# A change to a kernel

A Trainium2 kernel in raw Bass. Each change is traced through the code before it is run; then its result is given, and at the end why.

## The inputs

From the reference program:

~~~python
kernel_name = 'mk_metaformer_d1_conv_nchw512_r4_ecfa96'
~~~

The reference program's inputs, by name, type and shape:

~~~text
x: float32 [4, 128, 16, 16]
L0_conv_norm_g: float32 [128]
L0_conv_norm_b: float32 [128]
L0_conv_in_proj_w: float32 [128, 32]
L0_conv_conv_w: float32 [64, 4]
L0_conv_conv_b: float32 [64]
L0_conv_x_proj_w: float32 [34, 64]
L0_conv_dt_proj_w: float32 [64, 2]
L0_conv_dt_proj_b: float32 [64]
L0_conv_A_log: float32 [64, 16]
L0_conv_D_param: float32 [64]
L0_conv_out_proj_w: float32 [32, 64]
L0_conv_proj_w: float32 [128, 128]
L0_conv_proj_b: float32 [128]
L0_conv_skip_scale: float32 [1]
L0_ffn_router_w: float32 [16, 128]
L0_ffn_gate_w: float32 [16, 128, 256]
L0_ffn_up_w: float32 [16, 128, 256]
L0_ffn_down_w: float32 [16, 256, 128]
~~~

## The kernel

This version passes the check below.

~~~python
from contextlib import ExitStack
import numpy as np
import concourse.bass as bass
from concourse import mybir
P = 128
BATCH, C, T = 4, 128, 256
CHUNKS, DM, DI = 4, 32, 64
PAIRS = CHUNKS // 2
NS = 16
RANK = 2
TAPS = 4
E, F = 16, 256
FH = F // P
HALVES = 2
N = BATCH * T // HALVES
GROUPS = HALVES * PAIRS
DTK = 2 * RANK + 1
LN2 = float(np.log(2.0))
LOG1P = (2.00000001, 0.66666317, 0.40024839, 0.27961494, 0.28174741)
BLK = N // P
EPS_IN, EPS = 1e-6, 1e-5
WCH = 2
CHUNKS_W = 2 * E // WCH
SCAN0, SCAN1 = 0, PAIRS * NS
STEPS = GROUPS * NS
POOL0 = 3 * NS
LEAD_END = POOL0 + 2
SCAN_SLOTS = 14
STAGES = 8
ACT_ROUNDS = 4
BACK_STEP = SCAN1 + 1
LAST_RESTS = 4
WARM_STEPS = 8
BACK_PE = {1: 1, 2: 2, 3: 3, 6: 5, 7: 6, 8: 7, 11: 9, 13: 11}
BACK_ACT = {3: 3, 4: 4, 8: 7, 9: 8, 11: 9, 12: 10, 14: 12}
BACK_DVE = {0: 0, 1: 1, 2: 2, 5: 4, 6: 5, 7: 6, 10: 8, 11: 9, 12: 10, 14: 12}
LATE = (3, 7, 11)
ITEMS = 13
F32, F32R, U32 = mybir.dt.float32, mybir.dt.float32r, mybir.dt.uint32
ALU, ACT = mybir.AluOpType, mybir.ActivationFunctionType
COLS = {}
_at = 0
for _name, _width in (("norm_g", 1), ("norm_b", 1), ("proj_b", 1), ("skip", 1), ("conv_w", TAPS), ("conv_b", 1),
                      ("D", 1), ("A_log", NS), ("in_x", P), ("in_z", P), ("bc", P), ("dt_in", 2 * RANK),
                      ("dt_out", P), ("out", 2 * DM), ("proj", P), ("router", E)):
    COLS[_name] = (_at, _at + _width)
    _at += _width
NPACK = _at
def build(nc, x, params, gate_w, up_w, down_w, out):
    with ExitStack() as ctx:
        def sb(name, shape, dt=F32):
            return ctx.enter_context(nc.sbuf_tensor(name, shape, dt))
        bank = [ctx.enter_context(nc.psum_tensor(f"bank{i}", [P, N], F32)) for i in range(8)]
        STATE_SUM = (7, 6, 6)
        BACK = ((4, 5), (2, 3))
        YSUM, SPREAD = 6, 7
        GATE, UP = (4, 0), (5, 1)
        def b_bank(k):
            return (2, 1)[k % 2] if k < LEAD_END else 2
        def c_bank(k):
            return (3, 0)[k % 2] if k < LEAD_END else 3
        def dt_bank(gr):
            return 3 + gr if gr else 0
        def before(bank_of, k):
            return max((j + 1 for j in range(k) if bank_of(j) == bank_of(k)), default=0)
        X = sb("X", [P, HALVES, N])
        par = sb("par", [P, NPACK])
        W_hi = [sb("Wg_hi", [P, E, F], F32R), sb("Wu_hi", [P, E, F], F32R)]
        W_lo = [sb("Wg_lo", [P, E, F], F32R), sb("Wu_lo", [P, E, F], F32R)]
        Wd = sb("Wd", [P, E, FH, C])
        mean_w = sb("mean_w", [P, P])
        cst = sb("cst", [P, 5])
        ident = sb("ident", [P, P])
        iota_e = sb("iota_e", [P, BLK, E])
        sel = sb("sel", [P, NS, P], F32R)
        sel_e = sb("sel_e", [P // 2, E], F32R)
        A = sb("A", [P, NS])
        xm = sb("xm", [P, HALVES, N])
        sq = sb("sq", [P, HALVES, N])
        chk = sb("chk", [P, HALVES, N])
        xc = sb("xc", [P, GROUPS, N])
        zs = sb("zs", [P, GROUPS, N])
        dt = sb("dt", [P, GROUPS, N])
        y = sb("y", [P, GROUPS, N])
        top = sb("top", [P, BLK, 8])
        topi = sb("topi", [P, BLK, 8], U32)
        topf = sb("topf", [P, BLK, 2])
        w01 = sb("w01", [P, BLK, 2])
        e1 = sb("e1", [P, BLK, 1])
        cpad = sb("cpad", [P, BLK, P // 2])
        CE = sb("CE", [P // 2, HALVES, N], F32R)
        tn_hi = sb("tn_hi", [P, HALVES, N], F32R)
        tn_lo = sb("tn_lo", [P, HALVES, N], F32R)
        xs_hi = sb("xs_hi", [P, 2, N], F32R)
        xs_lo = sb("xs_lo", [P, 2, N], F32R)
        with ExitStack() as scan_ctx:
            def scan_sb(name, shape, dt=F32):
                return scan_ctx.enter_context(nc.sbuf_tensor(name, shape, dt))
            ring = scan_sb("ring", [P, 5 * 3, N])
            dtx = scan_sb("dtx", [P, GROUPS, N])
            BC = scan_sb("BC", [P, GROUPS, N], F32R)
        u, Bs, h, hc, dA = (ring[:, 3 * i:3 * i + 3] for i in range(5))
        Wd_hi = sb("Wd_hi", [P, E, FH, C], F32R)
        Wd_lo = sb("Wd_lo", [P, E, FH, C], F32R)
        hid_hi = sb("hid_hi", [P, 3, N], F32R)
        hid_lo = sb("hid_lo", [P, 3, N], F32R)
        xs = xc[:, 0, :]
        th = dt[:, 0:FH]
        hid = (y[:, 0:FH], zs[:, 0:FH])
        var_in_w = xc[:, 0, 0:P]
        unit = xc[:, 1, 0:32]
        L = [chk[:, hb, 0:BLK * E].rearrange("p (b e) -> p b e", e=E) for hb in range(HALVES)]
        oh = [chk[:, hb, BLK * E:3 * BLK * E].rearrange("p (j b e) -> p j b e", j=2, e=E) for hb in range(HALVES)]
        tn = xm
        dtr = ring[0:DTK, 5:5 + GROUPS]
        lr = y
        lw = dtx
        stages = [ring[:, 9 + i] for i in range(4)] + [b[:, hb] for b in (sq, xm) for hb in range(HALVES)]
        def stage(c):
            return stages[c % STAGES].rearrange("p (e f) -> p e f", f=F)
        def weight_chunk(c):
            return c * WCH // E, slice(c * WCH % E, c * WCH % E + WCH)
        eps_in, eps, zero, mln2, rest_row = (cst[:, i:i + 1] for i in range(5))
        def p(name):
            a, b = COLS[name]
            return par[:, a:b]
        names = ("x_in0 x_in1 par_in wd_in const0 const1 ident_r sel0 sel1 sel_r sele_r A_r cen_r sq_r mean_r "
                 "var_r ln_r rstd_r norm_r chk_r xi_r z_r tap0_r conv_r xc_r zs_r bc_r dtraw_r dtr_r dtp_r bch_r "
                 "bcl_r abs_r lz_r lw_r lq_r lp_r dt_r dtx_r pB pC Bs_r dA_r u_r scan_r hc_r red_r acc_r yg_r y_r "
                 "op_r y2_r y3_r pj_r x1_r tn_r tnh_r tnl_r lg_r L_r top_r topi_r topf_r dif_r ex_r sum_r w0_r "
                 "w1_r eq_r ow_r ce_r tr_r ceh_r cel_r ceb_r xs_r xsh_r xsl_r g_r up_r th_r m_r hid_r yd_r res_r "
                 "out_d w_hi w_hi2 w_lo wd_hi wd_lo hidh_r hidl_r rest0").split() + [f"w_in{c}" for c in range(CHUNKS_W)]
        S = {n: ctx.enter_context(nc.semaphore(n)) for n in names}
        def acc_count(k):
            return sum(1 for i in range(POOL0, k) if i % NS)
        step_at = {t * SCAN_SLOTS // (STEPS - LEAD_END): LEAD_END + t for t in range(STEPS - LEAD_END)}
        step_at[SCAN_SLOTS] = STEPS
        def beside(slot):
            return step_at.get(slot)
        def down_in_parts(slot):
            return FH * E <= slot < FH * (HALVES * E - 1)
        def down_chunk(slot):
            i = slot - SCAN_SLOTS - 3
            return i if i in range(E // 2) else None
        def back_item(slot):
            i = slot - SCAN_SLOTS - 1
            return i if i in range(ITEMS) and slot < FH * E else None
        block = ctx.enter_context(nc.Block())
        @block.sync
        def _(sp):
            for hb in range(HALVES):
                sp.dma_start(X[:, hb, :].rearrange("p (b t) -> p b t", t=T),
                             x[2 * hb:2 * hb + 2].rearrange("b c t -> c b t")).then_inc(S[f"x_in{hb}"], 16)
            for c in range(CHUNKS_W):
                if c >= STAGES:
                    sp.wait_ge(S["w_lo"], c - STAGES + 1)
                elif c >= STAGES - HALVES:
                    sp.wait_ge(S["chk_r"], c - (STAGES - HALVES) + 1)
                elif c >= STAGES - 2 * HALVES:
                    sp.wait_ge(S["norm_r"], c - (STAGES - 2 * HALVES) + 1)
                w, es = weight_chunk(c)
                sp.dma_start(stage(c), (gate_w, up_w)[w][es].rearrange("e h f -> h e f"))\
                    .then_inc(S[f"w_in{c}"], 16)
                if c == STAGES - 1:
                    sp.dma_start(Wd[:], down_w.rearrange("e (f p) h -> p e f h", p=P)).then_inc(S["wd_in"], 16)
            for hb in range(HALVES):
                sp.wait_ge(S["res_r"], hb + 1)
                sp.dma_start(out[2 * hb:2 * hb + 2].rearrange("b c t -> c b t"),
                             X[:, hb, :].rearrange("p (b t) -> p b t", t=T)).then_inc(S["out_d"], 16)
            sp.wait_ge(S["out_d"], 16 * HALVES)
        @block.gpsimd
        def _(pool):
            g = nc.gpsimd
            g.memset(mean_w[:], 1.0 / C).then_inc(S["const0"], 1)
            g.memset(var_in_w, (1.0 + EPS) / C).then_inc(S["const0"], 1)
            for i, value in enumerate((EPS_IN * EPS, EPS, 0.0, -LN2)):
                g.memset(cst[:, i:i + 1], value).then_inc(S["const0"], 1)
            g.memset(rest_row, 0.0).then_inc(S["rest0"], 1)
            for row in (32, 96):
                pool.wait_ge(S["rest0"], 1 + row // 96)
                g.memset(cst[row:row + 32, 4:5], -1.0).then_inc(S["rest0"], 1)
            pool.wait_ge(S["rest0"], 3)
            g.memset(unit, 0.0).then_inc(S["sel0"], 1)
            pool.wait_ge(S["sel0"], 1)
            for q in range(4):
                v = unit[32 * q:32 * q + 32, :]
                g.affine_select(out=v, in_=v, compare_op=ALU.not_equal, fill=1.0, base=0,
                                pattern=[[-1, 32]], channel_multiplier=1).then_inc(S["sel1"], 1)
            pool.wait_ge(S["sel1"], 4)
            g.memset(dtr, 1.0).then_inc(S["const1"], 1)
            g.memset(cpad[:], 0.0).then_inc(S["const1"], 1)
            g.iota(iota_e[:], pattern=[[0, BLK], [1, E]], base=0, channel_multiplier=0,
                   allow_small_or_imprecise_dtypes=True).then_inc(S["const1"], 1)
            g.memset(ident[:], 0.0).then_inc(S["sel0"], 1)
            pool.wait_ge(S["sel0"], 2)
            g.affine_select(out=ident[:], in_=ident[:], compare_op=ALU.not_equal, fill=1.0, base=0,
                            pattern=[[-1, P]], channel_multiplier=1).then_inc(S["ident_r"], 1)
            def split_rest(c):
                if c < ACT_ROUNDS:
                    pool.wait_ge(S["w_hi"], c + 1)
                else:
                    pool.wait_ge(S["w_hi2"], c - ACT_ROUNDS + 1)
                w, es = weight_chunk(c)
                g.tensor_tensor(W_lo[w][:, es], stage(c), W_hi[w][:, es].bitcast(F32), ALU.subtract)\
                    .then_inc(S["w_lo"], 1)
            for c in range(CHUNKS_W - LAST_RESTS):
                split_rest(c)
            def scan_source(gr):
                pool.wait_ge(S["dt_r"], gr + 1)
                g.tensor_tensor(dtx[:, gr, :], dt[:, gr, :], xc[:, gr, :], ALU.mult).then_inc(S["dtx_r"], 1)
            def scan_input(k):
                pool.wait_ge(S["Bs_r"], k + 1)
                if k >= 3:
                    pool.wait_ge(S["scan_r"], 2 * (k - 2))
                g.tensor_tensor(u[:, k % 3], dtx[:, k // NS, :], Bs[:, k % 3], ALU.mult).then_inc(S["u_r"], 1)
            def add_state(k):
                if k > POOL0:
                    pool.wait_ge(S["hc_r"], k + 1)
                    pool.wait_ge(S["acc_r"], acc_count(k))
                    g.tensor_tensor(y[:, k // NS, :], y[:, k // NS, :], hc[:, k % 3], ALU.add).then_inc(S["acc_r"], 1)
            def split_scaled(k):
                pool.wait_ge(S["xsh_r"], k + 1)
                if k >= 2:
                    pool.wait_ge(S["up_r"], FH * (k - 1))
                g.tensor_tensor(xs_lo[:, k % 2, :], xs, xs_hi[:, k % 2, :].bitcast(F32), ALU.subtract)\
                    .then_inc(S["xsl_r"], 1)
            scan_source(0)
            for k in range(SCAN0, LEAD_END + 1):
                if k % NS == 0:
                    pool.wait_ge(S["dtx_r"], k // NS + 1)
                scan_input(k)
                if k % 6 == 2 and k // 6 in range(1, GROUPS):
                    scan_source(k // 6)
                if k - 2 in range(LAST_RESTS):
                    split_rest(CHUNKS_W - LAST_RESTS + k - 2)
                add_state(k - 2)
            split_scaled(0)
            for slot in range(FH * E):
                k = beside(slot)
                if k is not None and k + 1 < STEPS:
                    scan_input(k + 1)
                if slot % FH == 0:
                    split_scaled(slot // FH + 1)
                if k is not None:
                    add_state(k - 1)
                c = down_chunk(slot)
                if c is not None:
                    pool.wait_ge(S["wd_hi"], c + 1)
                    es = slice(2 * c, 2 * c + 2)
                    g.tensor_tensor(Wd_lo[:, es], Wd[:, es], Wd_hi[:, es].bitcast(F32), ALU.subtract)\
                        .then_inc(S["wd_lo"], 1)
            def split_hidden(k, f):
                pool.wait_ge(S["hidh_r"], FH * (k - E) + f + 1)
                i = (FH * k + f) % 3
                g.tensor_tensor(hid_lo[:, i], hid[k % 2][:, f, :], hid_hi[:, i].bitcast(F32),
                                ALU.subtract).then_inc(S["hidl_r"], 1)
            for k in range(E, HALVES * E):
                for f in range(FH):
                    slot = FH * k + f
                    if down_in_parts(slot - 1):
                        split_hidden((slot - 1) // FH, (slot - 1) % FH)
                    if f == 0 and k + 1 < HALVES * E:
                        split_scaled(k + 1)
        @block.scalar
        def _(act):
            a = nc.scalar
            act.dma_start(par[:], params).then_inc(S["par_in"], 16)
            a.preload_act_table_set("natural_log_exp_and_others")
            act.wait_ge(S["par_in"], 16)
            act.wait_ge(S["const0"], 6)
            a.activation(A[:], p("A_log"), ACT.Exp, bias=zero).then_inc(S["A_r"], 1)
            def square(hb, n):
                act.wait_ge(S["cen_r"], n + 1)
                a.activation(sq[:, hb, :], xm[:, hb, :], ACT.Square, bias=zero).then_inc(S["sq_r"], 1)
            def inverse_std(hb, n, b, bias):
                act.wait_ge(S["var_r"], n + 1)
                a.activation(sq[:, hb, :], bank[b][:], ACT.Ln, bias=bias).then_inc(S["ln_r"], 1)
                act.wait_ge(S["ln_r"], n + 1)
                a.activation(sq[:, hb, :], sq[:, hb, :], ACT.Exp, scale=-0.5, bias=zero).then_inc(S["rstd_r"], 1)
            def round_weights(c):
                act.wait_ge(S[f"w_in{c}"], 16)
                w, es = weight_chunk(c)
                a.activation(W_hi[w][:, es], stage(c), ACT.Copy).then_inc(S["w_hi"], 1)
            for hb in range(HALVES):
                square(hb, hb)
            for hb in range(HALVES):
                inverse_std(hb, hb, 2 + hb, eps_in)
            a.preload_act_table_set("silu_and_others")
            def copy_rank(gr):
                act.wait_ge(S["dtraw_r"], gr + 1)
                a.activation(dtr[0:2 * RANK, gr, :], bank[gr][0:2 * RANK, :], ACT.Copy).then_inc(S["dtr_r"], 1)
            def round_bc(gr):
                act.wait_ge(S["bc_r"], gr + 1)
                a.activation(BC[:, gr, :], bank[4 + gr][:], ACT.Copy).then_inc(S["bch_r"], 1)
            def magnitude(gr):
                act.wait_ge(S["dtp_r"], gr + 1)
                a.activation(dt[:, gr, :], bank[dt_bank(gr)][:], ACT.Abs, bias=zero).then_inc(S["abs_r"], 1)
            def softplus_z(gr):
                act.wait_ge(S["abs_r"], gr + 1)
                a.activation(dt[:, gr, :], dt[:, gr, :], ACT.Sigmoid, scale=-1.0, bias=mln2).then_inc(S["lz_r"], 1)
            def gate_z(gr):
                act.wait_ge(S["z_r"], gr + 1)
                a.activation(zs[:, gr, :], bank[gr][:], ACT.Silu, bias=zero).then_inc(S["zs_r"], 1)
            def present_tap(gr):
                act.wait_ge(S["xi_r"], gr + 1)
                cw = COLS["conv_w"][0] + TAPS - 1
                a.activation(y[:, gr, :], bank[4 + gr][:], ACT.Copy, scale=par[:, cw:cw + 1]).then_inc(S["tap0_r"], 1)
            def convolved(gr):
                hb, q = divmod(gr, PAIRS)
                act.wait_ge(S["conv_r"], (TAPS - 1) * PAIRS * hb + (TAPS - 2) * PAIRS + q + 1)
                a.activation(xc[:, gr, :], y[:, gr, :], ACT.Silu, bias=p("conv_b")).then_inc(S["xc_r"], 1)
            for c in (0, 1):
                round_weights(c)
            for gr in (0, 1):
                present_tap(gr)
            for gr in (0, 1):
                gate_z(gr)
            for c in (2, 3):
                round_weights(c)
            for gr in (2, 3):
                present_tap(gr)
            for gr in (0, 1):
                convolved(gr)
            for gr in (2, 3):
                gate_z(gr)
            act.wait_ge(S["const1"], 3)
            for gr in (0, 1):
                copy_rank(gr)
                round_bc(gr)
            for gr in (2, 3):
                convolved(gr)
            for gr in (0, 1):
                magnitude(gr)
            a.preload_act_table_set("sigmoid_and_others")
            softplus_z(0)
            softplus_z(1)
            for gr in (2, 3):
                copy_rank(gr)
                round_bc(gr)
            for gr in (2, 3):
                magnitude(gr)
            def copy_b(k):
                act.wait_ge(S["pB"], k + 1)
                if k >= 3:
                    act.wait_ge(S["u_r"], k - 2)
                a.activation(Bs[:, k % 3], bank[b_bank(k)][:], ACT.Copy).then_inc(S["Bs_r"], 1)
            def decay(k):
                if k >= 3:
                    act.wait_ge(S["scan_r"], 2 * (k - 2))
                s = k % NS
                a.activation(dA[:, k % 3], dt[:, k // NS, :], ACT.Exp, scale=A[:, s:s + 1], bias=zero)\
                    .then_inc(S["dA_r"], 1)
            def scan_step(k):
                if k + 2 < STEPS:
                    decay(k + 2)
                if k + 3 < STEPS:
                    copy_b(k + 3)
            for gr in (2, 3):
                softplus_z(gr)
            for k in range(3):
                copy_b(k)
            a.preload_act_table_set("natural_log_exp_and_others")
            act.wait_ge(S["A_r"], 2)
            act.wait_ge(S["w_lo"], CHUNKS_W - LAST_RESTS)
            act.wait_ge(S["dt_r"], 1)
            for k in range(2):
                decay(k)
            for k in range(SCAN0, SCAN1):
                if (k + 2) % NS == 0:
                    act.wait_ge(S["dt_r"], (k + 2) // NS + 1)
                scan_step(k)
            def back(hb, i):
                bk = BACK[hb]
                if i == 3:
                    square(hb, HALVES + 2 * hb)
                if i in (4, 8) and hb:
                    a.preload_act_table_set("natural_log_exp_and_others")
                if i == 4:
                    inverse_std(hb, HALVES + 2 * hb, bk[0], eps)
                if i == 7:
                    square(hb, HALVES + 2 * hb + 1)
                if i == 8:
                    inverse_std(hb, HALVES + 2 * hb + 1, bk[1], eps)
                if i in (4, 8) and hb:
                    a.preload_act_table_set("exp_and_others")
                if i == 9:
                    act.wait_ge(S["tn_r"], hb + 1)
                    a.activation(tn_hi[:, hb, :], tn[:, hb, :], ACT.Copy).then_inc(S["tnh_r"], 1)
                if i == 10:
                    act.wait_ge(S["dif_r"], hb + 1)
                    a.activation(e1[:], e1[:], ACT.Exp, bias=zero).then_inc(S["ex_r"], 1)
                if i == 12:
                    act.wait_ge(S["tr_r"], BLK * (hb + 1))
                    a.activation(CE[:, hb, :], bank[bk[1]][0:64, :], ACT.Copy).then_inc(S["ceh_r"], 1)
            def round_scaled(k):
                act.wait_ge(S["xs_r"], k + 1)
                if k >= 2:
                    act.wait_ge(S["up_r"], FH * (k - 1))
                a.activation(xs_hi[:, k % 2, :], xs, ACT.Copy).then_inc(S["xsh_r"], 1)
            def round_hidden(k, f):
                act.wait_ge(S["hid_r"], FH * k + f + 1)
                slot = FH * k + f
                if slot >= FH * E + 3:
                    act.wait_ge(S["yd_r"], slot - 2)
                a.activation(hid_hi[:, slot % 3], hid[k % 2][:, f, :], ACT.Copy).then_inc(S["hidh_r"], 1)
            def gate_tanh(k, f):
                act.wait_ge(S["g_r"], FH * k + f + 1)
                if k:
                    act.wait_ge(S["hid_r"], FH * (k - 1) + f + 1)
                a.activation(th[:, f, :], bank[GATE[f]][:], ACT.Tanh, scale=0.5, bias=zero).then_inc(S["th_r"], 1)
            for k in range(SCAN1, LEAD_END):
                back(0, BACK_ACT.get(k - BACK_STEP))
                if k == LEAD_END - 1:
                    round_scaled(0)
                scan_step(k)
            a.preload_act_table_set("exp_and_others")
            for k in range(HALVES * E):
                for f in range(FH):
                    gate_tanh(k, f)
                    j = beside(FH * k + f)
                    if j is not None and j < STEPS:
                        scan_step(j)
                    back(1, back_item(FH * k + f))
                    if down_in_parts(FH * k + f - 1):
                        round_hidden((FH * k + f - 1) // FH, (FH * k + f - 1) % FH)
                    if f == 0 and k + 1 < HALVES * E:
                        round_scaled(k + 1)
                    c = down_chunk(FH * k + f)
                    if c is not None:
                        act.wait_ge(S["acc_r"], acc_count(STEPS))
                        a.activation(Wd_hi[:, 2 * c:2 * c + 2], Wd[:, 2 * c:2 * c + 2], ACT.Copy)\
                            .then_inc(S["wd_hi"], 1)
        @block.vector
        def _(dve):
            v = nc.vector
            def centre(hb, n, b, src):
                dve.wait_ge(S["mean_r"], n + 1)
                v.tensor_tensor(xm[:, hb, :], src, bank[b][:], ALU.subtract).then_inc(S["cen_r"], 1)
            def scale(hb, n, name="norm_r"):
                dve.wait_ge(S["rstd_r"], n + 1)
                v.tensor_tensor(xm[:, hb, :], xm[:, hb, :], sq[:, hb, :], ALU.mult).then_inc(S[name], 1)
            for hb in range(HALVES):
                centre(hb, hb, hb, X[:, hb, :])
            dve.wait_ge(S["sel1"], 4)
            v.tensor_copy(sel[:].rearrange("r s (j d) -> r s j d", j=2),
                          unit.rearrange("r (j s o) -> r s j o", j=2, o=1).broadcast_to([P, NS, 2, DI]))\
                .then_inc(S["sel_r"], 1)
            v.tensor_scalar(sel_e[:], unit[0:64, 0:E], 0.5, None, ALU.mult).then_inc(S["sele_r"], 1)
            dve.wait_ge(S["A_r"], 1)
            v.tensor_scalar(A[:], A[:], -1.0, None, ALU.mult).then_inc(S["A_r"], 1)
            for hb in range(HALVES):
                scale(hb, hb)
            dve.wait_ge(S["par_in"], 16)
            for hb in range(HALVES):
                dve.wait_ge(S["norm_r"], hb + 1)
                v.tensor_scalar(chk[:, hb, :], xm[:, hb, :], p("norm_g"), p("norm_b"), ALU.mult, ALU.add)\
                    .then_inc(S["chk_r"], 1)
            cw = COLS["conv_w"][0]
            for hb in range(HALVES):
                for tap in range(1, TAPS):
                    for gr in range(PAIRS * hb, PAIRS * (hb + 1)):
                        w = par[:, cw + TAPS - 1 - tap:cw + TAPS - tap]
                        src = bank[4 + gr][:].rearrange("p (b t) -> p b t", t=T)[:, :, 0:T - tap]
                        dst = y[:, gr, :].rearrange("p (b t) -> p b t", t=T)[:, :, tap:T]
                        if tap == 1:
                            dve.wait_ge(S["tap0_r"], gr + 1)
                        else:
                            dve.wait_ge(S["conv_r"], ((TAPS - 1) * hb + tap - 2) * PAIRS + gr % PAIRS + 1)
                        v.scalar_tensor_tensor(dst, src, w, dst, ALU.mult, ALU.add).then_inc(S["conv_r"], 1)
            def bc_rest(gr):
                dve.wait_ge(S["bch_r"], gr + 1)
                v.scalar_tensor_tensor(BC[:, gr, :], BC[:, gr, :].bitcast(F32), rest_row, bank[4 + gr][:],
                                       ALU.mult, ALU.add).then_inc(S["bcl_r"], 1)
            def square_z(gr):
                dve.wait_ge(S["lz_r"], gr + 1)
                v.tensor_tensor(lw[:, gr, :], dt[:, gr, :], dt[:, gr, :], ALU.mult).then_inc(S["lw_r"], 1)
            def softplus(gr, i):
                if i == 0:
                    dve.wait_ge(S["lw_r"], gr + 1)
                    v.tensor_scalar(lr[:, gr, :], lw[:, gr, :], LOG1P[4], LOG1P[3], ALU.mult, ALU.add)\
                        .then_inc(S["lq_r"], 1)
                elif i < 4:
                    dve.wait_ge(S["lq_r"], 4 * gr + i)
                    v.scalar_tensor_tensor(lr[:, gr, :], lr[:, gr, :], 0.0 if i == 1 else LOG1P[4 - i], lw[:, gr, :],
                                           ALU.add, ALU.mult).then_inc(S["lq_r"], 1)
                elif i == 4:
                    dve.wait_ge(S["lq_r"], 4 * gr + 4)
                    v.scalar_tensor_tensor(lr[:, gr, :], lr[:, gr, :], LOG1P[0], dt[:, gr, :], ALU.add, ALU.mult)\
                        .then_inc(S["lp_r"], 1)
                else:
                    dve.wait_ge(S["lp_r"], gr + 1)
                    v.scalar_tensor_tensor(dt[:, gr, :], bank[dt_bank(gr)][:], 0.0, lr[:, gr, :], ALU.max, ALU.add)\
                        .then_inc(S["dt_r"], 1)
            dve.wait_ge(S["rest0"], 3)
            def round_weights(c):
                dve.wait_ge(S[f"w_in{c}"], 16)
                w, es = weight_chunk(c)
                v.tensor_copy(W_hi[w][:, es], stage(c)).then_inc(S["w_hi2"], 1)
            bc_rest(0)
            for c in range(ACT_ROUNDS, ACT_ROUNDS + 4):
                round_weights(c)
            bc_rest(1)
            for c in range(ACT_ROUNDS + 4, CHUNKS_W - LAST_RESTS):
                round_weights(c)
            square_z(0)
            for i in range(6):
                softplus(0, i)
                if i == 2:
                    bc_rest(2)
            bc_rest(3)
            for c in range(CHUNKS_W - LAST_RESTS, CHUNKS_W):
                round_weights(c)
            for gr in range(1, GROUPS):
                square_z(gr)
            dve.wait_ge(S["w_lo"], CHUNKS_W - LAST_RESTS)
            def scan(k):
                dve.wait_ge(S["dA_r"], k + 1)
                dve.wait_ge(S["u_r"], k + 1)
                if k >= 3:
                    dve.wait_ge(S["hc_r"], k - 2)
                for b in range(2):
                    t = slice(b * T, (b + 1) * T)
                    v.tensor_tensor_scan(h[:, k % 3, t], dA[:, k % 3, t], u[:, k % 3, t], 0.0,
                                         ALU.mult, ALU.add).then_inc(S["scan_r"], 1)
            def weigh(k):
                dve.wait_ge(S["pC"], k + 1)
                dve.wait_ge(S["scan_r"], 2 * (k + 1))
                if k >= 3:
                    dve.wait_ge(S["red_r"], min(k - 2, POOL0))
                if k - 3 > POOL0:
                    dve.wait_ge(S["acc_r"], acc_count(k - 2))
                dst = y[:, k // NS, :] if k == POOL0 else hc[:, k % 3]
                v.tensor_tensor(dst, h[:, k % 3], bank[c_bank(k)][:], ALU.mult).then_inc(S["hc_r"], 1)
            def finish_group(gr):
                if gr < GROUPS - 1:
                    dve.wait_ge(S["red_r"], NS * (gr + 1))
                    total = bank[STATE_SUM[gr]][:]
                else:
                    dve.wait_ge(S["acc_r"], acc_count(STEPS))
                    total = y[:, gr, :]
                v.scalar_tensor_tensor(y[:, gr, :], xc[:, gr, :], p("D"), total, ALU.mult, ALU.add)\
                    .then_inc(S["yg_r"], 1)
                dve.wait_ge(S["yg_r"], gr + 1)
                v.tensor_tensor(y[:, gr, :], y[:, gr, :], zs[:, gr, :], ALU.mult).then_inc(S["y_r"], 1)
            def back(hb, i):
                bk = BACK[hb]
                if i == 0:
                    finish_group(PAIRS * hb + 1)
                if i == 1:
                    dve.wait_ge(S["op_r"], hb + 1)
                    v.scalar_tensor_tensor(chk[:, hb, :], chk[:, hb, :], p("skip"), bank[bk[0]][:], ALU.mult, ALU.add)\
                        .then_inc(S["y2_r"], 1)
                if i == 2:
                    dve.wait_ge(S["w_lo"], CHUNKS_W)
                    centre(hb, HALVES + 2 * hb, bk[1], chk[:, hb, :])
                if i == 4:
                    scale(hb, HALVES + 2 * hb)
                    dve.wait_ge(S["norm_r"], HALVES + hb + 1)
                    v.tensor_scalar(chk[:, hb, :], xm[:, hb, :], p("norm_g"), p("norm_b"), ALU.mult, ALU.add)\
                        .then_inc(S["y3_r"], 1)
                if i == 5:
                    dve.wait_ge(S["pj_r"], hb + 1)
                    v.scalar_tensor_tensor(X[:, hb, :], bank[bk[1]][:], p("proj_b"), X[:, hb, :], ALU.add, ALU.add)\
                        .then_inc(S["x1_r"], 1)
                if i == 6:
                    centre(hb, HALVES + 2 * hb + 1, bk[0], X[:, hb, :])
                if i == 8:
                    scale(hb, HALVES + 2 * hb + 1, "tn_r")
                if i == 9:
                    dve.wait_ge(S["tnh_r"], hb + 1)
                    v.tensor_tensor(tn_lo[:, hb, :], tn[:, hb, :], tn_hi[:, hb, :].bitcast(F32), ALU.subtract)\
                        .then_inc(S["tnl_r"], 1)
                if i == 9:
                    dve.wait_ge(S["lg_r"], hb + 1)
                    v.tensor_copy(L[hb].rearrange("p b e -> p (b e)"), bank[bk[0]][:, 0:BLK * E]).then_inc(S["L_r"], 1)
                    dve.wait_ge(S["L_r"], hb + 1)
                    for b in range(BLK):
                        v.max(top[:, b, :], L[hb][:, b, :]).then_inc(S["top_r"], 1)
                    for b in range(BLK):
                        dve.wait_ge(S["top_r"], BLK * hb + b + 1)
                        v.max_index(topi[:, b, :], top[:, b, :], L[hb][:, b, :]).then_inc(S["topi_r"], 1)
                    v.tensor_tensor(e1[:], top[:, :, 1:2], top[:, :, 0:1], ALU.subtract).then_inc(S["dif_r"], 1)
                    dve.wait_ge(S["topi_r"], BLK * (hb + 1))
                    v.tensor_copy(topf[:], topi[:, :, 0:2]).then_inc(S["topf_r"], 1)
                if i == 10:
                    dve.wait_ge(S["topf_r"], hb + 1)
                    for j in range(2):
                        v.tensor_tensor(oh[hb][:, j], iota_e[:], topf[:, :, j:j + 1].broadcast_to([P, BLK, E]),
                                        ALU.is_equal).then_inc(S["eq_r"], 1)
                    dve.wait_ge(S["ex_r"], hb + 1)
                    v.tensor_scalar(w01[:, :, 0:1], e1[:], 1.0, None, ALU.add).then_inc(S["sum_r"], 1)
                    dve.wait_ge(S["sum_r"], hb + 1)
                    v.reciprocal(w01[:, :, 0:1], w01[:, :, 0:1]).then_inc(S["w0_r"], 1)
                    dve.wait_ge(S["w0_r"], hb + 1)
                    v.tensor_tensor(w01[:, :, 1:2], e1[:], w01[:, :, 0:1], ALU.mult).then_inc(S["w1_r"], 1)
                    dve.wait_ge(S["w1_r"], hb + 1)
                    for j in range(2):
                        dve.wait_ge(S["eq_r"], 2 * hb + j + 1)
                        w = w01[:, :, j:j + 1].broadcast_to([P, BLK, E])
                        v.tensor_tensor(oh[hb][:, j], oh[hb][:, j], w, ALU.mult).then_inc(S["ow_r"], 1)
                    dve.wait_ge(S["ow_r"], 2 * hb + 2)
                    for part in range(2):
                        v.tensor_tensor(cpad[:, :, 32 * part:32 * part + E], oh[hb][:, 0], oh[hb][:, 1], ALU.add)\
                            .then_inc(S["ce_r"], 1)
                if i == 12:
                    dve.wait_ge(S["ceh_r"], hb + 1)
                    v.tensor_tensor(CE[32:64, hb, :], bank[bk[1]][32:64, :], CE[32:64, hb, :].bitcast(F32),
                                    ALU.subtract).then_inc(S["cel_r"], 1)
            def scale_tokens(k):
                dve.wait_ge(S["ceb_r"], k + 1)
                if k:
                    dve.wait_ge(S["xsl_r"], k)
                v.tensor_tensor(xs, tn[:, k // E, :], bank[SPREAD][:], ALU.mult).then_inc(S["xs_r"], 1)
            def gate(k, f):
                dve.wait_ge(S["th_r"], FH * k + f + 1)
                v.scalar_tensor_tensor(th[:, f, :], th[:, f, :], 1.0, bank[GATE[f]][:], ALU.add, ALU.mult)\
                    .then_inc(S["m_r"], 1)
            def result(hb):
                dve.wait_ge(S["yd_r"], (hb + 1) * E * FH)
                v.tensor_tensor(X[:, hb, :], X[:, hb, :], bank[YSUM][:], ALU.add).then_inc(S["res_r"], 1)
            def hidden(k, f):
                dve.wait_ge(S["up_r"], FH * k + f + 1)
                dve.wait_ge(S["m_r"], FH * k + f + 1)
                if k >= E + 2:
                    dve.wait_ge(S["hidl_r"], FH * (k - 2 - E) + f + 1)
                elif k >= 2:
                    dve.wait_ge(S["yd_r"], FH * (k - 2) + f + 1)
                v.tensor_tensor(hid[k % 2][:, f, :], th[:, f, :], bank[UP[f]][:], ALU.mult).then_inc(S["hid_r"], 1)
            for k in range(SCAN0, SCAN1):
                scan(k)
                if k:
                    weigh(k - 1)
                if k // 6 + 1 < GROUPS:
                    softplus(k // 6 + 1, k % 6)
                if k == NS + 3:
                    finish_group(0)
            for k in range(SCAN1, LEAD_END):
                scan(k)
                weigh(k - 1)
                back(0, BACK_DVE.get(k - BACK_STEP))
                if k == LEAD_END - 2:
                    scale_tokens(0)
            weigh(LEAD_END - 1)
            for k in range(HALVES * E):
                for f in range(FH):
                    if f == 0 and k + 1 < HALVES * E:
                        scale_tokens(k + 1)
                    gate(k, f)
                    j = beside(FH * k + f)
                    if j is not None and j < STEPS:
                        scan(j)
                    hidden(k, f)
                    if j is not None and j > LEAD_END:
                        weigh(j - 1)
                    back(1, back_item(FH * k + f))
                    if k == 0 and f == 0:
                        finish_group(2)
                if k == E:
                    result(0)
            result(1)
        @block.tensor
        def _(pe):
            t = nc.tensor
            pe.wait_ge(S["const0"], 2)
            def mm(o, w, r, name, start=True, stop=True):
                return t.matmul(o, w, r, start=start, stop=stop).then_inc(S[name], 1)
            def mean(b, src):
                mm(bank[b][:], mean_w[:], src, "mean_r")
            def variance(hb, n, b, w):
                pe.wait_ge(S["sq_r"], n + 1)
                mm(bank[b][:], w, sq[:, hb, :], "var_r")
            def keep_warm(count, b=7):
                for _ in range(count):
                    t.matmul(bank[b][:, 0:P], mean_w[:], mean_w[:], start=True, stop=True)
            keep_warm(8)
            for hb in range(HALVES):
                pe.wait_ge(S[f"x_in{hb}"], 16)
                mean(hb, X[:, hb, :])
            for hb in range(HALVES):
                variance(hb, hb, 2 + hb, var_in_w)
            keep_warm(12)
            pe.wait_ge(S["par_in"], 16)
            for hb in range(HALVES):
                pe.wait_ge(S["chk_r"], hb + 1)
                for q in range(PAIRS):
                    rows = slice(64 * q, 64 * q + 64)
                    mm(bank[4 + 2 * hb + q][:], p("in_x")[rows], chk[rows, hb, :], "xi_r")
                if hb == 0:
                    pe.wait_ge(S["cen_r"], HALVES)
                    pe.wait_ge(S["ln_r"], HALVES)
                for q in range(PAIRS):
                    rows = slice(64 * q, 64 * q + 64)
                    mm(bank[2 * hb + q][:], p("in_z")[rows], chk[rows, hb, :], "z_r")
            def project_dt(gr):
                pe.wait_ge(S["dtr_r"], gr + 1)
                if gr:
                    pe.wait_ge(S["bcl_r"], gr)
                mm(bank[dt_bank(gr)][:], p("dt_out")[0:DTK], dtr[:, gr, :], "dtp_r")
            for hb in range(HALVES):
                for gr in range(PAIRS * hb, PAIRS * (hb + 1)):
                    pe.wait_ge(S["xc_r"], gr + 1)
                    pe.wait_ge(S["zs_r"], gr + 1)
                    mm(bank[gr][0:2 * RANK, :], p("dt_in"), xc[:, gr, :], "dtraw_r")
                    mm(bank[4 + gr][:], p("bc"), xc[:, gr, :], "bc_r")
                for gr in range(PAIRS * hb, PAIRS * (hb + 1)):
                    project_dt(gr)
            pe.wait_ge(S["sel_r"], 1)
            pe.wait_ge(S["ident_r"], 1)
            pe.wait_ge(S["bcl_r"], 1)
            def sum_state(k):
                gr, s = divmod(k, NS)
                if k == 2 * NS:
                    pe.wait_ge(S["yg_r"], 2)
                elif k == NS:
                    pe.wait_ge(S["dt_r"], GROUPS)
                pe.wait_ge(S["hc_r"], k + 1)
                mm(bank[STATE_SUM[gr]][:], ident[:], hc[:, k % 3], "red_r", s == 0, s == NS - 1)
            def spread_b(k, idle=0):
                if before(b_bank, k):
                    pe.wait_ge(S["Bs_r"], before(b_bank, k))
                keep_warm(idle, b_bank(k))
                mm(bank[b_bank(k)][:], sel[0:64, k % NS, :], BC[0:64, k // NS, :], "pB")
            def spread_c(k):
                if before(c_bank, k):
                    pe.wait_ge(S["hc_r"], before(c_bank, k))
                mm(bank[c_bank(k)][:], sel[64:128, k % NS, :], BC[64:128, k // NS, :], "pC")
            pe.wait_ge(S["sele_r"], 1)
            for k in range(3):
                spread_b(k)
            spread_c(0)
            pe.wait_ge(S["bcl_r"], GROUPS)
            keep_warm(8)
            pe.wait_ge(S["dt_r"], 1)
            for k in range(SCAN0, SCAN1):
                spread_b(k + 3, 2 if k < WARM_STEPS else 0)
                if k >= 2:
                    sum_state(k - 2)
                if k + 1 < SCAN1:
                    spread_c(k + 1)
            def back(hb, i):
                bk = BACK[hb]
                if i == 1:
                    for q in range(PAIRS):
                        pe.wait_ge(S["y_r"], 2 * hb + q + 1)
                        o = t.matmul(bank[bk[0]][64 * q:64 * q + 64, :], p("out"), y[:, 2 * hb + q, :],
                                     start=True, stop=True)
                    o.then_inc(S["op_r"], 1)
                if i == 2:
                    pe.wait_ge(S["y2_r"], hb + 1)
                    mean(bk[1], chk[:, hb, :])
                if i == 3:
                    variance(hb, HALVES + 2 * hb, bk[0], mean_w[:])
                if i == 5:
                    pe.wait_ge(S["y3_r"], hb + 1)
                    mm(bank[bk[1]][:], p("proj"), chk[:, hb, :], "pj_r")
                if i == 6:
                    pe.wait_ge(S["x1_r"], hb + 1)
                    mean(bk[0], X[:, hb, :])
                if i == 7:
                    variance(hb, HALVES + 2 * hb + 1, bk[1], mean_w[:])
                if i == 9:
                    pe.wait_ge(S["tn_r"], hb + 1)
                    for b in range(BLK):
                        o = t.matmul(bank[bk[0]][:, b * E:(b + 1) * E], tn[:, hb, b * P:(b + 1) * P], p("router"),
                                     start=True, stop=True)
                    o.then_inc(S["lg_r"], 1)
                if i == 11:
                    pe.wait_ge(S["ce_r"], 2 * (hb + 1))
                    for b in range(BLK):
                        t.transpose(bank[bk[1]][0:64, b * P:(b + 1) * P], cpad[:, b, :], ident[:])\
                            .then_inc(S["tr_r"], 1)
            def spread_gate(k):
                pe.wait_ge(S["cel_r"], k // E + 1)
                if k:
                    pe.wait_ge(S["xs_r"], k)
                mm(bank[SPREAD][:], sel_e[:, k % E:k % E + 1].broadcast_to([P // 2, P]), CE[:, k // E, :], "ceb_r")
            def product(b, w_hi, w_lo, hi, lo, name, first=True, last=True):
                t.matmul(bank[b][:], w_hi, hi, start=first, stop=False)
                t.matmul(bank[b][:], w_hi, lo, start=False, stop=False)
                mm(bank[b][:], w_lo, hi, name, False, last)
            def project(b, w, k, f, hi, lo, name):
                ws = slice(f * P, (f + 1) * P)
                product(b, W_hi[w][:, k % E, ws], W_lo[w][:, k % E, ws], hi, lo, name)
            def down(k, f):
                e = k % E
                if down_in_parts(FH * k + f):
                    pe.wait_ge(S["hidl_r"], FH * (k - E) + f + 1)
                else:
                    pe.wait_ge(S["hid_r"], FH * k + f + 1)
                i = (FH * k + f) % 3
                first, last = e == 0 and f == 0, e == E - 1 and f == FH - 1
                if first:
                    if k:
                        pe.wait_ge(S["res_r"], k // E)
                        pe.wait_ge(S["wd_lo"], E // 2)
                    else:
                        pe.wait_ge(S["yg_r"], 3)
                if not down_in_parts(FH * k + f):
                    mm(bank[YSUM][:], Wd[:, e, f, :], hid[k % 2][:, f, :], "yd_r", first, last)
                else:
                    product(YSUM, Wd_hi[:, e, f, :], Wd_lo[:, e, f, :], hid_hi[:, i], hid_lo[:, i], "yd_r", first, last)
            for k in range(SCAN1, LEAD_END):
                if k == LEAD_END - 2:
                    spread_gate(0)
                spread_b(k + 3)
                spread_c(k)
                if k - 2 < POOL0:
                    sum_state(k - 2)
                back(0, BACK_PE.get(k - BACK_STEP))
            for k in range(LEAD_END - 2, POOL0):
                sum_state(k)
            pe.wait_ge(S["wd_in"], 16)
            pe.wait_ge(S["w_lo"], CHUNKS_W)
            for k in range(HALVES * E):
                hb = k // E
                for f in range(FH):
                    slot = FH * k + f
                    if f == 0:
                        if k + 1 < HALVES * E:
                            spread_gate(k + 1)
                        pe.wait_ge(S["tnl_r"], hb + 1)
                    if slot == 1:
                        pe.wait_ge(S["hc_r"], LEAD_END)
                        pe.wait_ge(S["Bs_r"], LEAD_END)
                    if slot >= FH:
                        pe.wait_ge(S["m_r"], slot - 1)
                    project(GATE[f], 0, k, f, tn_hi[:, hb, :], tn_lo[:, hb, :], "g_r")
                    if back_item(slot - 1) in LATE:
                        back(1, back_item(slot - 1))
                    j = beside(slot)
                    if j is not None and j + 3 < STEPS:
                        spread_b(j + 3)
                    if f == 0:
                        pe.wait_ge(S["xsl_r"], k + 1)
                    if slot >= FH:
                        pe.wait_ge(S["hid_r"], slot - 1)
                    project(UP[f], 1, k, f, xs_hi[:, k % 2, :], xs_lo[:, k % 2, :], "up_r")
                    if 1 <= k <= E:
                        down(k - 1, f)
                    elif slot - 3 >= FH * E:
                        down((slot - 3) // FH, (slot - 3) % FH)
                    if j is not None and j > LEAD_END:
                        spread_c(j - 1)
                    if back_item(slot) not in LATE:
                        back(1, back_item(slot))
            for slot in range(FH * HALVES * E - 3, FH * HALVES * E):
                down(slot // FH, slot % FH)
def kernel(**inputs):
    import concourse.bacc as bacc
    from concourse.bass_utils import run_bass_kernel_spmd as run
    a = {k.removeprefix("L0_"): np.asarray(v) for k, v in inputs.items()}
    par = np.zeros((P, NPACK), np.float32)
    def put(name, m, row=0, col=0):
        c0 = COLS[name][0] + col
        par[row:row + m.shape[0], c0:c0 + m.shape[1]] = m
    put("norm_g", a["conv_norm_g"][:, None])
    put("norm_b", a["conv_norm_b"][:, None])
    put("proj_b", a["conv_proj_b"][:, None])
    put("skip", np.broadcast_to(a["conv_skip_scale"][:, None], (P, 1)))
    put("proj", a["conv_proj_w"].T)
    put("router", a["ffn_router_w"].T)
    for j in range(2):
        for name, key in (("conv_b", "conv_conv_b"), ("D", "conv_D_param")):
            put(name, a[key][:, None], DI * j)
        put("conv_w", a["conv_conv_w"], DI * j)
        put("A_log", a["conv_A_log"], DI * j)
        put("dt_in", a["conv_x_proj_w"].T[:, 0:RANK], DI * j, RANK * j)
        put("dt_out", a["conv_dt_proj_w"].T, RANK * j, DI * j)
        put("dt_out", a["conv_dt_proj_b"][None, :], 2 * RANK, DI * j)
        put("out", a["conv_out_proj_w"].T, DI * j, DM * j)
        for part in range(2):
            for i in range(2):
                rows = a["conv_x_proj_w"].T[:, RANK + NS * i:RANK + NS * (i + 1)]
                put("bc", rows, DI * j, 64 * i + 32 * part + NS * j)
    for q in range(CHUNKS):
        put("in_x", a["conv_in_proj_w"].T[:, 0:DI], DM * q, DI * (q % 2))
        put("in_z", a["conv_in_proj_w"].T[:, DI:2 * DI], DM * q, DI * (q % 2))
    arrays = {"x": np.ascontiguousarray(a["x"].reshape(BATCH, C, T)), "params": par, "gate_w": a["ffn_gate_w"],
              "up_w": a["ffn_up_w"], "down_w": a["ffn_down_w"]}
    nc = bacc.Bacc("TRN2", target_bir_lowering=False, num_devices=1)
    args = [nc.dram_tensor(k, v.shape, F32, kind="ExternalInput").ap() for k, v in arrays.items()]
    out = nc.dram_tensor("out", (BATCH, C, T), F32, kind="ExternalOutput").ap()
    build(nc, *args, out)
    r = run(nc, [arrays], core_ids=[0])
    return r.results[0]["out"].reshape(BATCH, C, 16, 16)
~~~

## The check

Each version is built for the chip and then run in the instruction-level simulator with its race detector on. The run must end, and the outputs must be finite and agree with the reference within bounds. A version can fail by a data race, a semaphore race, a deadlock, NaN or inf, wrong values, a read of memory that it has not written, or a refusal by the build. The simulator fills memory that was never written with NaN and refuses most reads of bytes that still belong to an earlier tile.

## Change 1, to the kernel above

~~~diff
--- before.py
+++ after.py
@@ -27,7 +27,7 @@
 LEAD_END = POOL0 + 2
 SCAN_SLOTS = 14
 STAGES = 8
-ACT_ROUNDS = 4
+ACT_ROUNDS = 5
 BACK_STEP = SCAN1 + 1
 LAST_RESTS = 4
 WARM_STEPS = 8
~~~

### Trace

1. The diff has one hunk: `ACT_ROUNDS` goes from 4 to 5. The name is used in `split_rest` on gpsimd (the choice between `w_hi` and `w_hi2`, and the offset into `w_hi2`), and in two DVE loops, `range(ACT_ROUNDS, ACT_ROUNDS + 4)` and `range(ACT_ROUNDS + 4, CHUNKS_W - LAST_RESTS)`. The buffers touched are `W_hi`, `W_lo` and the staging slots. No shape, bank or allocation changes.

2. Constants: `CHUNKS_W = 2 * E // WCH` = 32 // 2 = 16, `LAST_RESTS` = 4, `STAGES` = 8. `weight_chunk(4)` gives w = 8 // 16 = 0 and experts 8 and 9 of the gate weights.

3. DVE loops by hand. Formerly they covered 4..7, 8..11 and 12..15. Now they cover 5..8, 9..11 and 12..15. DVE issues 11 rounds in total, the first for chunk 5, and `w_hi2` can reach at most 11. Chunk 4 is no longer rounded on DVE.

4. Does ACT take chunk 4 over? Its rounds are `for c in (0, 1): round_weights(c)` and `for c in (2, 3): round_weights(c)`. These are literal tuples that do not mention `ACT_ROUNDS`. The only increment of `w_hi` in the listing is in that ACT `round_weights`, `.then_inc(S["w_hi"], 1)`. Four calls leave `w_hi` at 4 for good. So no instruction writes `W_hi[0][:, 8:10]`.

5. gpsimd runs `for c in range(CHUNKS_W - LAST_RESTS): split_rest(c)`, that is c = 0..11.
   - c = 0: `c < ACT_ROUNDS`, wait `w_hi >= 1`, met.
   - c = 3: wait `w_hi >= 4`, met after the last ACT round; `w_lo` becomes 4.
   - c = 4: 4 < 5, wait `w_hi >= 5`. By step 4 the final value is 4, so this wait can never be met.
   - c = 5 would wait `w_hi2 >= 1`, which pairs correctly with DVE's first round, but it is behind c = 4 in the same stream.

   Might another path raise `w_hi`? DVE increments `w_hi2`, a different semaphore; the DMAs increment `w_in{c}`. None does.

6. What follows from the stuck gpsimd stream? `w_lo` stays at 4. SP waits `S["w_lo"], c - STAGES + 1`: chunks 8, 9, 10 and 11 need 1, 2, 3 and 4 and are loaded; chunk 12 needs 5 and SP stops there. The output DMAs come after it and never issue.

7. DVE: rounding chunks 5..11 waits `w_in5`..`w_in11`, all of which arrive. `bc_rest(0)`, `bc_rest(1)`, the softplus of group 0, `bc_rest(2)` and `bc_rest(3)` wait only on ACT and PE work and proceed. Then `round_weights(12)` waits `w_in12 >= 16`, which SP never issues, so DVE halts.

8. ACT reaches `act.wait_ge(S["w_lo"], CHUNKS_W - LAST_RESTS)`, needing 12 against 4, and halts. PE passes `dt_r >= 1`, then `spread_b(3)` needs `Bs_r` from `copy_b(0)`, which ACT issued before its stop. `spread_c(1)` has its own bank, but by k = 1 `spread_b(4)` waits `Bs_r >= 3`, met, and k = 2 needs `sum_state(0)` with `hc_r >= 1`, which DVE never gives. Every engine ends waiting.

9. Does a fault come before the hang? Chunk 8 is now rounded before `bc_rest(1)`. Stage slot 0 is `ring[:, 9]`, refilled only after `w_lo >= 1`, and gpsimd's subtraction for chunk 0 waited for ACT's read of that slot through `w_hi >= 1`. DVE reads chunk 8 after `w_in8 >= 16`, full completion, which the Trainium skill says in its DMA page means all data landed. That access is ordered. Could moving chunk 8 ahead of `bc_rest(1)` close a cycle of its own? Chunk 8 needs gpsimd's chunk 0, which needs ACT's first round; that precedes any use of `bcl_r` by group 1, so no cycle forms there.

10. Could the unwritten `W_hi` for chunk 4 be read first as NaN? Its gpsimd reader sits after the unmet wait, and its PE reader is past `pe.wait_ge(S["w_lo"], CHUNKS_W)`, needing 16. Neither is reached. The operands of the executed instructions stay legal, and nothing grows in space.

11. Weighing: the unmet `w_hi >= 5` is certain on every schedule and precedes the unwritten read of `W_hi` for experts 8 and 9. The forecast is that the run stops with gpsimd at `split_rest(4)` and the other engines queued behind it: a deadlock.

Verdict before the run: it deadlocks (chance of passing: 1 in 100).

### Result

The version deadlocked.

~~~text
DeadlockException: Deadlock detected!
simulate(): machine quiescent with 58 timeline(s) still parked — deadlock:
  core 0 I-134: parked on SemWait { wait: SyncWait { sync_type: semaphore, id: 186, ant_name: Some("w_hi"), wait_mode: sem_ge_imm, wait_value: Some(5), wait_reg: None }, receive_overhead_ns: 35 }
  core 0 I-1489: parked on SemWait { wait: SyncWait { sync_type: semaphore, id: 206, ant_name: Some("w_in12"), wait_mode: sem_ge_imm, wait_value: Some(16), wait_reg: None }, receive_overhead_ns: 7 }
[cut]
~~~

## Trying a fix

Steps 4 and 5 found it: I-134 is parked on `w_hi` for 5, and I-1489 on `w_in12` for 16, as in step 7. The rest is cut. ACT must round chunk 4, since `ACT_ROUNDS = 5` assigns it there; its second literal tuple should follow the constant.

~~~diff
--- before.py
+++ after.py
@@ -316,5 +316,5 @@
             for gr in (0, 1):
                 gate_z(gr)
-            for c in (2, 3):
+            for c in range(2, ACT_ROUNDS):
                 round_weights(c)
             for gr in (2, 3):
~~~

ACT now raises `w_hi` to 5 and writes `W_hi[0][:, 8:10]`. Its new wait on `w_in4` needs only `norm_r >= 1`, produced earlier. Chunk 12 overwrites `sq[:, 0]` after `w_lo >= 5`, which follows ACT's read through `w_hi >= 5`. DVE's eleven rounds match the `w_hi2` offsets. The risk is a hidden cycle from ACT waiting before taps 2 and 3, but chunk 4's load needs nothing from them, and no space is added. Chance of passing: 95 in 100.

The patched version passed the check.

The run confirms that the patched version ends with values within bounds and no reported race; it was not run on a chip. The patch cures the fault and adds no semaphore wait beyond chunk 4's own `w_in4`. It gives up no part of the change: ACT takes chunk 4, ahead of `present_tap(2)`. The tuple `(0, 1)` stays literal, so an `ACT_ROUNDS` below 2 would still disagree with it.

## Why change 1 failed

The deciding rule comes from the code: a wait must not exceed the total its increments can reach. Before the change, `ACT_ROUNDS = 4` equalled ACT's four literal rounds, and c = 4 waited for `w_hi2 >= 1`, which DVE's round of chunk 4 raised. A chip would hang too (not run): the Trainium skill's page on debugging hangs lists an unsatisfiable set of semaphore waits as a cause of hangs.

The trace in hindsight. The forecast was right. Step 5 decided it, and steps 6 and 7 foresaw the park on `w_in12`.

Step 8 is false in two places. "`spread_b(3)` needs `Bs_r` from `copy_b(0)`": bank 1 was last used at k = 1, so it waits for `Bs_r >= 2`, reached by `copy_b(1)`. "k = 2 needs `sum_state(0)`": PE already stops in trip k = 1, where `spread_c(2)` reuses bank 3 and waits for `hc_r >= 1`. Neither alters the outcome. Step 7's "wait only on ACT and PE work" is also inexact: the softplus of group 0 waits on DVE's own `lw_r`, `lq_r` and `lp_r` as well, all of which are reached.

The second fault of steps 4 and 10, the unwritten `W_hi` for chunk 4, is not reached in the failing run; the patched version lacks it, since ACT rounds chunks 0..4 and DVE rounds 5..15.

To carry over. When a constant divides work between engines, check that every loop using that division agrees with the constant's new value, and count each semaphore's increments against the largest value waited for. Here ACT's literal tuples did not follow `ACT_ROUNDS`.
